# A change to a kernel

A Trainium2 kernel in raw Bass for eight cores. Each change is traced through the code before it is run; then its result is given, and at the end why.

## The inputs

The reference program's inputs, by name, type and shape, before any split over the cores:

~~~text
dense_ctx: float32 [512, 16]
ids: int32 [512, 64]
tbl_0: float32 [12500, 16]
tbl_1: float32 [1000, 16]
tbl_2: float32 [1000, 16]
tbl_3: float32 [125000, 16]
tbl_4: float32 [12500, 16]
tbl_5: float32 [1250, 16]
tbl_6: float32 [12500, 16]
tbl_7: float32 [125000, 16]
tbl_8: float32 [1000, 16]
tbl_9: float32 [1250, 16]
tbl_10: float32 [125000, 16]
tbl_11: float32 [12500, 16]
tbl_12: float32 [1250, 16]
tbl_13: float32 [125000, 16]
tbl_14: float32 [1250, 16]
tbl_15: float32 [1000, 16]
tbl_16: float32 [1250, 16]
tbl_17: float32 [1250, 16]
tbl_18: float32 [12500, 16]
tbl_19: float32 [1000, 16]
tbl_20: float32 [12500, 16]
tbl_21: float32 [12500, 16]
tbl_22: float32 [12500, 16]
tbl_23: float32 [125000, 16]
tbl_24: float32 [1250, 16]
tbl_25: float32 [12500, 16]
tbl_26: float32 [125000, 16]
tbl_27: float32 [1000, 16]
tbl_28: float32 [1250, 16]
tbl_29: float32 [1000, 16]
tbl_30: float32 [125000, 16]
tbl_31: float32 [1250, 16]
tbl_32: float32 [125000, 16]
tbl_33: float32 [12500, 16]
tbl_34: float32 [125000, 16]
tbl_35: float32 [1000, 16]
tbl_36: float32 [1250, 16]
tbl_37: float32 [1000, 16]
tbl_38: float32 [12500, 16]
tbl_39: float32 [12500, 16]
tbl_40: float32 [1250, 16]
tbl_41: float32 [125000, 16]
tbl_42: float32 [125000, 16]
tbl_43: float32 [12500, 16]
tbl_44: float32 [1250, 16]
tbl_45: float32 [1000, 16]
tbl_46: float32 [12500, 16]
tbl_47: float32 [125000, 16]
tbl_48: float32 [12500, 16]
tbl_49: float32 [1000, 16]
tbl_50: float32 [125000, 16]
tbl_51: float32 [12500, 16]
tbl_52: float32 [12500, 16]
tbl_53: float32 [1000, 16]
tbl_54: float32 [12500, 16]
tbl_55: float32 [1250, 16]
tbl_56: float32 [1000, 16]
tbl_57: float32 [1000, 16]
tbl_58: float32 [1000, 16]
tbl_59: float32 [1250, 16]
tbl_60: float32 [12500, 16]
tbl_61: float32 [1250, 16]
tbl_62: float32 [1250, 16]
tbl_63: float32 [1000, 16]
W_top1: float32 [400, 512]
b_top1: float32 [512]
W_top2: float32 [512, 256]
b_top2: float32 [256]
W_top3: float32 [256, 1]
L0_rec_W0: float32 [4096, 128]
L0_rec_W1: float32 [8192, 128]
L0_rec_W2: float32 [8192, 128]
~~~

## The kernel

This version passes the check below. Parts that the changes do not touch are left out, as marked.

~~~python
from contextlib import ExitStack
import numpy as np
import concourse.bass as bass
from concourse import mybir
ALU = mybir.AluOpType
ACT = mybir.ActivationFunctionType
AX = mybir.AxisListType
F32 = mybir.dt.float32
F32R = mybir.dt.float32r
I32 = mybir.dt.int32
CORES = 8
P = 128
B = 512
S = B // CORES
F = 64
D = 16
N = 128
TS = P // D
TILES = S // TS
H1, H2 = 512, 256
BLOCK = 32
GROUPS = [[0], [1], [2, 3], [4, 5], [6, 7]]
NG = len(GROUPS)
GROUP_OF = {t: g for g, tiles in enumerate(GROUPS) for t in tiles}
WIDE = max(len(tiles) for tiles in GROUPS) * P
WIDTH = [len(tiles) * P for tiles in GROUPS]
LOOKUPS = [len(tiles) * TS // 2 for tiles in GROUPS]
LOOKUP0 = [sum(LOOKUPS[:g]) for g in range(NG)]
TURN = 4
NT0 = BLOCK // 2 + 1
WARMUP = 7
TURN_LEAD = 2
TURNED = [1, 2, 3, 4, 8, 12, 16]
ZBUFS = 12
POOL_PRODUCTS = [[] for _ in GROUPS]
Z_INDEX = {}
# ... lines 37 to 39 left out
POOL_Z = [sum(len(POOL_PRODUCTS[h]) for h in range(g)) for g in range(NG + 1)]
DVE_Z = [g * NT0 - POOL_Z[g] for g in range(NG + 1)]
QUAD = 4
QUADS = F // QUAD
SLOTS = TILES * QUADS
YBANKS = 5
TMPS = 6
ROLES = [
    "DDFPPDPVPDPPDPPP",
    "FPDPPPDPPDPPDPVD",
    "FDPDPVPDPDPDPDPD",
    "FDPDPVPDPDPDPDPD",
    "FDPDPVPDPDPDPDPD",
    "FDPDPVPDPDPDQDQD",
    "FDPDPDQDPDQDQDDD",
    "FPDPDQQDQQQDDDDD",
]
ROLE = "".join(ROLES)
FIRST_D = [t * QUADS + ROLES[t].index("D") for t in range(TILES)]
ADD_LAG = 3
CHUNKS = 8
CH = F // CHUNKS
AHEAD = 3
WHOLE_QUADS = 11
EARLY = -1
HIGH_AT = [-1, 0, 1, 3, 4, 6, 8, 9]
LOW_AT = [1, 3, 14, 18, 20, 7, 9, 11]
HIGH_ORDER = sorted(range(CHUNKS), key=lambda c: HIGH_AT[c])
LOW_ORDER = sorted(range(CHUNKS), key=lambda c: LOW_AT[c])
HIGH0_AFTER = 0
BASE1_AT = 2
W0_SUM_AT = 8
def spread(g, head, tail):
    first, last = GROUPS[g - 1][0] * QUADS + head, (GROUPS[g - 1][-1] + 1) * QUADS - tail
    return [first + j * (last - first) // (STEPS - 1) for j in range(STEPS)]
L0_LAG = 5
STEPS = NT0 + L0_LAG
HEAD = [None, 4, 1, 5, 0]
TAIL = [None, 5, 5, 5, 5]
STEP_SLOT = [None] + [spread(g, HEAD[g], TAIL[g]) for g in range(1, NG)]
POOL_LEAD = 2
POOL_PRODUCTS_AT = {}
for g in range(1, NG):
    for n in POOL_PRODUCTS[g]:
        POOL_PRODUCTS_AT.setdefault(STEP_SLOT[g][n] - POOL_LEAD, []).append((g, n))
HALVES = 5
HALVES_SLOT = [None] + [GROUPS[g][0] * QUADS - HALVES for g in range(1, NG)]
XT_AT = [None, 3, 0, 5, 0]
XT_SLOT = [None] + [GROUPS[g - 1][0] * QUADS + XT_AT[g] for g in range(1, NG)]
FOLD_FROM = [5] * (TILES - 1) + [3]
H1_SLOT = [10] * (TILES - 1) + [8]
G_SLOT = [15] * (TILES - 1) + [11]
BD_SLOT = [12] * (TILES - 2) + [2, 2]
SH = S // 2
LIN1_BANK = [None, 3, 4, 0]
LIN1_SLOT = {SLOTS - 2: 1, SLOTS - 1: 2}
G_LAST_BANK = [1, 2]
NARROW = SLOTS - 2
L2_FROM = 122
L2_STEP = 11
L2_SECOND = F // 2
COLS = P // SH
LATE_LOOKUPS = [(2, k) for k in range(LOOKUPS[2])]
LOOKUP_FROM = {3: 6, 4: 32}
LOOKUP_STEP = 2
LOOKUP_SLOT = {}
# ... lines 106 to 108 left out
EARLY_LOOKUPS = [(g, k) for g in range(2) for k in range(LOOKUPS[g])]
def acc_ops():
    ops = [(k, 0, k) for k in range(SLOTS) if ROLE[k] == "D"]
    ops += [(v_slot(k), 1, k) for k in range(SLOTS) if ROLE[k] == "V"]
    return [k for _, _, k in sorted(ops)]
def v_slot(k):
    t = k // QUADS
    return min(k + (ADD_LAG if t < TILES - 1 else 1), (t + 1) * QUADS - 1)
ACC_INDEX = {k: e for e, k in enumerate(acc_ops())}
ACT_QUADS = [k for k in range(SLOTS) if ROLE[k] != "D"]
ACT_INDEX = {k: e for e, k in enumerate(ACT_QUADS)}
SECOND = [t * QUADS + ROLES[t].index("P") for t in range(TILES)]
POOL_QUADS = [k for k in range(SLOTS) if ROLE[k] == "P" and k not in SECOND]
CHAIN = {k: 1 if k // QUADS >= TILES - 2 else sum(m // QUADS == k // QUADS and m < k for m in POOL_QUADS) % 2 for k in POOL_QUADS}
CHAIN_INDEX = {k: sum(m < k and CHAIN[m] == CHAIN[k] for m in POOL_QUADS) for k in POOL_QUADS}
SUM_QUADS = [k for k in range(SLOTS) if ROLE[k] == "Q"]
SUM_INDEX = {k: e for e, k in enumerate(SUM_QUADS)}
TMP_QUADS = [k for k in range(SLOTS) if ROLE[k] in "PVQ" and k not in SECOND]
TMP_INDEX = {k: e for e, k in enumerate(TMP_QUADS)}
CHUNKS_AT = {}
for c in range(CHUNKS):
    CHUNKS_AT.setdefault(min(k for k in range(WHOLE_QUADS, 2 * QUADS) if k % QUADS * QUAD // CH == c), []).append(c)
L2_FIELDS = {s: range(min(F, (s - L2_FROM) * L2_STEP), min(F, (s - L2_FROM + 1) * L2_STEP)) for s in range(L2_FROM, SLOTS)}
L2_LATE = range(min(F, max(0, SLOTS - L2_FROM) * L2_STEP), F)
W2_SLOT, W2_STEP, W2_LATE = 24, 5, 7
TOP_SLOT, TOP_STEP = 101, 3
def accs_by(t):
    return sum(k < t * QUADS for k in ACC_INDEX)
def adds_by(t, chain):
    return sum(k < t * QUADS and CHAIN[k] == chain for k in POOL_QUADS)
def sums_by(t):
    return sum(k < t * QUADS for k in SUM_QUADS)
def acts_by(t):
    return sum(k < t * QUADS for k in ACT_QUADS)
def tower(nc, tables, ids, mask, mask2, eye, eye2, eye4, w0a, w0b, w1, w2, dense, wt1, wt1d, bt1, wt2, bt2, wt3, y):
    with ExitStack() as ctx:
        def sb(name, shape, dt=F32):
            return ctx.enter_context(nc.sbuf_tensor(name, shape, dt))
        def psum(name, shape):
            return ctx.enter_context(nc.psum_tensor(name, shape, F32))
        def sem(name):
            return ctx.enter_context(nc.semaphore(name))
# ... lines 151 to 159 left out
        xa = sb("xa", [P, 2, WIDE])
        xb = sb("xb", [P, 2, WIDE])
# ... lines 162 to 165 left out
        w1_lo = sb("w1_lo", [P, F * N], F32R)
        w2_sb = sb("w2_sb", [P, F, N])
        gbuf = sb("gbuf", [P, F, S])
        z = sb("z", [P, ZBUFS, WIDE])
        h0_hi = sb("h0_hi", [P, 2, WIDE], F32R)
        h0_lo = sb("h0_lo", [P, 2, WIDE], F32R)
        xs = sb("xs", [P, TILES, F])
        xs_hi = sb("xs_hi", [P, TILES, F], F32R)
        xs_lo = sb("xs_lo", [P, TILES, F], F32R)
        bd_hi = sb("bd_hi", [P, 2, TS // 2, F], F32R)
        bd_lo = sb("bd_lo", [P, 2, TS // 2, F], F32R)
        acc_d = sb("acc_d", [P, 2, QUAD * N])
        acc_p = sb("acc_p", [P, 2, 2, QUAD * N])
        tmp = sb("tmp", [P, TMPS, QUAD * N])
# ... lines 180 to 186 left out
        dense_t = sb("dense_t", [P, S])
# ... lines 188 to 191 left out
        l0bank = psum("l0bank", [P, 512])
        gx = psum("gx", [P, 512])
        small = psum("small", [P, 512])
# ... lines 195 to 207 left out
        w2_in = sem("w2_in")
        top_in = sem("top_in")
        select_ready = sem("select_ready")
        selected = sem("selected")
        base_act = sem("base_act")
        base1_act = sem("base1_act")
        base_dve = sem("base_dve")
        base_in = [None, None] + [sem(f"base_in{g}") for g in range(2, NG)]
        turned = sem("turned")
        z_ready = sem("z_ready")
        z_pool = sem("z_pool")
        z_used = sem("z_used")
        h0_whole_ready = sem("h0_whole_ready")
        h0_hi_ready = sem("h0_hi_ready")
        h0_lo_ready = sem("h0_lo_ready")
        h0_summed = sem("h0_summed")
        xt_ready = sem("xt_ready")
# ... lines 225 to 230 left out
        act_quad = sem("act_quad")
        acc_half = sem("acc_half")
        pool_add = [sem("pool_add0"), sem("pool_add1")]
        pool_sum = sem("pool_sum")
        fold = sem("fold")
        bd_ready = sem("bd_ready")
        g_ready = sem("g_ready")
        g_taken = sem("g_taken")
        g_taken_last = sem("g_taken_last")
        l2_ready = sem("l2_ready")
        h2part_ready = sem("h2part_ready")
# ... lines 242 to 256 left out
        wt1d_sb = w0_flat[:, 3 * H1:3 * H1 + P]
        wt2_sb, wt3_sb, hid1, hid2, h2part = (
            z_flat[:, a:b].rearrange("p (k f) -> p k f", f=f) for a, b, f in
            ((0, 1024, H2), (1024, 1152, P), (1152, 1408, S), (1408, 1536, P), (1536, 1792, N)))
        wt3_sb, hid2 = wt3_sb[:, 0, :], hid2[:, 0, :]
        bt2_sb = z_flat[0:1, 1792:1792 + H2]
        W0_PARTS = [(1, 6), (6, 11), (11, NT0 - 1)]
        l0acc, xt, xt0 = l0bank[:, 0:WIDE], l0bank[:, WIDE:], yq[:, YBANKS - 1, 0:F]
        xa_out, xb_out = gx[:, 0:P], small[:, 0:P]
        xa_first, xb_first = [gx[:, 0:F], small[:, 0:F]], [yq[:, 1, 0:F], yq[:, 2, 0:F]]
        select_a, select_b = tmp[:, TMPS - 1, 0:P], tmp[:, TMPS - 1, P:2 * P]
        g_halves = [gx[:, 0:TS // 2 * F], small[:, 512 - TS // 2 * F:]]
        l2_out = [l0bank[:, 0:N], l0bank[:, N:2 * N]]
        g_last = [yq[:, bank, 0:TS // 2 * F] for bank in G_LAST_BANK]
        lin1_out = [gx[:, 0:S]] + [yq[:, bank, 0:S] for bank in LIN1_BANK[1:]]
        h2_out, lin2_out, y_out_bank = l0bank[:, 2 * N:2 * N + S], small[:, 512 - P:], yq[0:1, G_LAST_BANK[1], 0:S]
        sum_last = yq[:, G_LAST_BANK[0], 512 - TS:]
        dense_rows = [slice(m * BLOCK, m * BLOCK + D) for m in range(H1 // P)]
# ... lines 275 to 280 left out
        TOP_LOADED = 16 * (len(large_loads) + len(small_loads))
        block = ctx.enter_context(nc.Block())
        def raw_cols(g, rows):
            k = LOOKUP0[g]
            return raw[rows, k:k + LOOKUPS[g], :].rearrange("p k d -> p (k d)")
        def base_pieces(g):
            half, buf = WIDTH[g] // 2, g % 2
            pieces = []
            for h in range(2):
                cols, r0 = slice(h * half, (h + 1) * half), h * F
                pieces += [(xa[0:F, buf, cols], raw_cols(g, slice(r0, r0 + F))),
                           (xb[0:F, buf, cols], raw_cols(g, slice(r0, r0 + F))),
                           (xa[F:P, buf, cols], raw_cols(g, slice(r0, r0 + F))),
                           (xb[F:F + BLOCK, buf, cols], raw_cols(g, slice(r0 + BLOCK, r0 + F))),
                           (xb[F + BLOCK:P, buf, cols], raw_cols(g, slice(r0, r0 + BLOCK)))]
            return pieces
        def wait_product(engine, g, n):
            if n in POOL_PRODUCTS[g]:
                engine.wait_ge(z_pool, Z_INDEX[g, n] + 1)
            else:
                engine.wait_ge(z_ready, Z_INDEX[g, n] + 1)
        def make_product(engine, nc_engine, g, n, done):
            a, b = (0, TURN) if n == NT0 - 1 else (n // TURN, n % TURN)
            cols, zi = slice(0, WIDTH[g]), g * NT0 + n
            if n > 0 or g > 0:
                engine.wait_ge(turned, g * len(TURNED) + sum(m <= n for m in TURNED))
            if zi >= ZBUFS:
                engine.wait_ge(z_used, zi - ZBUFS + 1)
            in_a = xa_turned[:, a - 1, cols] if a else xa[:, g % 2, cols]
            in_b = xb_turned[:, b - 1, cols] if b else xb[:, g % 2, cols]
            nc_engine.tensor_tensor(z[:, zi % ZBUFS, cols], in_a, in_b, ALU.mult).then_inc(done, 1)
        def wait_base(engine, g):
            if g == 0:
                engine.wait_ge(base_act, 2)
                engine.wait_ge(base_dve, 2)
            elif g == 1:
                engine.wait_ge(base1_act, 2)
            else:
                engine.wait_ge(base_in[g], 16 * 10)
        def every_other_pair(ap, odd):
            return ap.rearrange("p (a b m) n -> p a b (m n)", b=2, m=2)[:, :, odd, :]
        def quads(sl):
            return sl.rearrange("p (m n) -> p m n", n=N)
        @block.sync
        def _(sp):
# ... lines 326 to 334 left out
            for c in range(CHUNKS):
# ... lines 336 to 338 left out
                if c == 0:
                    sp.dma_start(mask_sb[:], mask).then_inc(masks_in, 16)
                    sp.dma_start(half_mask[:], mask2).then_inc(masks_in, 16)
            def bring_base(g):
                sp.wait_ge(looked_up[g], 16 * LOOKUPS[g])
                sp.wait_ge(z_ready, DVE_Z[g - 1])
                if POOL_Z[g - 1] > 0:
                    sp.wait_ge(z_pool, POOL_Z[g - 1])
                sp.wait_ge(xt_ready, g - 1)
                for out, in_ in base_pieces(g):
                    sp.dma_start(out, in_).then_inc(base_in[g], 16)
            bring_base(2)
            sp.wait_ge(y_ready, WHOLE_QUADS)
            sp.wait_ge(w1_hi_ready, CHUNKS)
            sp.wait_ge(w1_lo_ready, len(LOW_ORDER))
            bring_base(3)
            for e in range(2 * CHUNKS):
                if e == W2_LATE:
                    bring_base(4)
                c = e // 2 * CH
                sp.wait_ge(y_ready, W2_SLOT + e * W2_STEP)
                sp.dma_start(every_other_pair(w2_sb[:, c:c + CH, :], e % 2), every_other_pair(w2[:, c:c + CH, :], e % 2)).then_inc(w2_in, 16)
            sp.wait_ge(z_used, NG * NT0)
            for out, in_ in small_loads:
                sp.dma_start(out, in_).then_inc(top_in, 16)
            for e, (out, in_) in enumerate(large_loads):
                sp.wait_ge(y_ready, TOP_SLOT + e * TOP_STEP)
                sp.dma_start(out, in_).then_inc(top_in, 16)
            sp.wait_ge(y_in_sbuf, 1)
            sp.dma_start(y, y_sb[:]).then_inc(y_out, 16)
# ... lines 369 to 371 left out
            def lookup(g, k):
                col = LOOKUP0[g] + k
                nc.gpsimd.indirect_dma_start(out=raw[:, col, :], out_offset=None, in_=tables,
                                             in_offset=bass.IndirectOffsetOnAxis(ap=idx[:, col:col + 1], axis=0)
                                             ).then_inc(looked_up[g], 16)
# ... lines 377 to 390 left out
            def add(k):
                t = k // QUADS
                chain = CHAIN[k]
                pool.wait_ge(act_quad, ACT_INDEX[k] + 1)
                if CHAIN_INDEX[k] > 0:
                    pool.wait_ge(pool_add[chain], 16 * CHAIN_INDEX[k])
                nc.gpsimd.dma_start(acc_p[:, t % 2, chain, :], tmp[:, TMP_INDEX[k] % TMPS, :], accum_op=ALU.add
                                    ).then_inc(pool_add[chain], 16)
            def pool_sum_quad(k):
                acc = acc_p[:, k // QUADS % 2, 0, :]
                pool.wait_ge(act_quad, ACT_INDEX[k] + 1)
                pool.wait_ge(pool_add[0], 16 * adds_by(k // QUADS + 1, 0))
                if SUM_INDEX[k] > 0:
                    pool.wait_ge(pool_sum, SUM_INDEX[k])
                nc.gpsimd.tensor_tensor(acc, acc, tmp[:, TMP_INDEX[k] % TMPS, :], ALU.add).then_inc(pool_sum, 1)
# ... lines 406 to 432 left out
        def _(act):
            def copy(out, in_, done):
                nc.scalar.activation(out, in_, ACT.Copy).then_inc(done, 1)
            def w1_high(c):
                act.wait_ge(w1_in[c], 16)
                copy(w1_hi[:, c * CH * N:(c + 1) * CH * N], stage[c].rearrange("p i n -> p (i n)"), w1_hi_ready)
            def high(g):
                act.wait_ge(z_used, (g + 1) * NT0)
                if g >= 2:
                    act.wait_ge(y_ready, (GROUPS[g - 2][-1] + 1) * QUADS)
                copy(h0_hi[:, g % 2, 0:WIDTH[g]], l0acc[:, 0:WIDTH[g]], h0_hi_ready)
            def x_out(g):
                act.wait_ge(xt_ready, g + 1)
                n = len(GROUPS[g])
                tiles, x = slice(GROUPS[g][0], GROUPS[g][0] + n), (xt[:, 0:n * F] if g > 0 else xt0).rearrange("p (t i) -> p t i", i=F)
                copy(xs[:, tiles, :], x, xs_ready)
                act.wait_ge(xs_ready, g + 1)
                copy(xs_hi[:, tiles, :], xs[:, tiles, :], xs_hi_ready)
            def scale(k):
                t, q = k // QUADS, k % QUADS
                if ROLE[k] == "F" or k == SECOND[t]:
                    act.wait_ge(xs_ready, GROUP_OF[t] + 1)
                    if t >= 2:
                        act.wait_ge(fold, 4 * (t - 2) + 2)
                    out = acc_p[:, t % 2, 0 if ROLE[k] == "F" else 1, :]
                else:
                    m = TMP_INDEX[k]
                    if m >= TMPS:
                        before = TMP_QUADS[m - TMPS]
                        if ROLE[before] == "P":
                            act.wait_ge(pool_add[CHAIN[before]], 16 * (CHAIN_INDEX[before] + 1))
                        elif ROLE[before] == "Q":
                            act.wait_ge(pool_sum, SUM_INDEX[before] + 1)
                        else:
                            act.wait_ge(acc_half, 2 * ACC_INDEX[before] + 2)
                    out = tmp[:, m % TMPS, :]
                act.wait_ge(y_ready, k + 1)
                for m in range(QUAD):
                    i = q * QUAD + m
                    ins = nc.scalar.activation(out[:, m * N:(m + 1) * N], yq[:, k % YBANKS, m * N:(m + 1) * N], ACT.Copy,
                                               scale=xs[:, t, i:i + 1])
                ins.then_inc(act_quad, 1)
            def g_out(t):
                act.wait_ge(g_ready, t + 1)
                for half in range(2):
                    s0 = t * TS + half * TS // 2
                    copy(gbuf[:, :, s0:s0 + TS // 2].rearrange("p i s -> p s i"), g_halves[half].rearrange("p (s i) -> p s i", i=F),
                         g_taken)
            def g_out_last(first, last):
                s0 = (TILES - 1) * TS
                copy(gbuf[:, first:last, s0:s0 + TS // 2].rearrange("p i s -> p s i"),
                     g_last[0].rearrange("p (s i) -> p s i", i=F)[:, :, first:last], g_taken)
            def h1_high(t):
                act.wait_ge(fold, 4 * t + 4)
                if t >= 2:
                    act.wait_ge(g_ready, t - 1)
                copy(h1_hi[:, t % 2, :], h1[:, t % 2, :], h1_hi_ready)
            act.wait_ge(ident_in, 16)
            for r0 in (0, F):
                rows, mid, end = slice(r0, r0 + F), r0 + BLOCK, r0 + F
                copy(select_a[rows, 0:F], ident[rows, r0:end], select_ready)
                copy(select_a[rows, F:P], ident[rows, r0:end], select_ready)
                copy(select_b[rows, 0:F], ident[rows, r0:end], select_ready)
                copy(select_b[rows, F:F + BLOCK], ident[rows, mid:end], select_ready)
                copy(select_b[rows, F + BLOCK:P], ident[rows, r0:mid], select_ready)
            for h in range(2):
                act.wait_ge(selected, 1 + h)
                copy(xa[:, 0, h * F:(h + 1) * F], xa_first[h], base_act)
            x_out(0)
            for e, c in enumerate(HIGH_ORDER):
                if e == HIGH0_AFTER:
                    act.wait_ge(z_used, NT0)
                    copy(h0_whole[:], l0acc[:, 0:P], h0_whole_ready)
                    high(0)
                if HIGH_AT[c] == EARLY:
                    w1_high(c)
            for s in range(SLOTS):
                t, q = s // QUADS, s % QUADS
                for c in HIGH_ORDER:
                    if HIGH_AT[c] == s:
                        w1_high(c)
                if s == BASE1_AT:
                    act.wait_ge(selected, 7)
                    copy(xa[:, 1, 0:P], xa_out, base1_act)
                    act.wait_ge(selected, 8)
                    copy(xb[:, 1, 0:P], xb_out, base1_act)
                for g in range(1, NG):
                    if s == XT_SLOT[g] + 1:
                        x_out(g)
                if ROLE[s] != "D":
                    scale(s)
                if t >= 1 and q == H1_SLOT[t]:
                    h1_high(t - 1)
                if t >= 2 and q == 0:
                    g_out(t - 2)
# ... lines 528 to 530 left out
                if s == (TILES - 1) * QUADS + G_SLOT[TILES - 1] + 1:
                    g_out(TILES - 2)
                    copy(h1sum[:, 0:S - TS], small[:, 0:S - TS], h1sum_part)
            act.wait_ge(l2_ready, 1)
            copy(h2part[:, 0, :], l2_out[0], h2part_ready)
            act.wait_ge(g_ready, TILES)
            g_out_last(0, L2_SECOND)
            g_out_last(L2_SECOND, F)
            copy(h1sum[:, S - TS:], sum_last, h2sum_ready)
            act.wait_ge(l2_ready, 2)
            copy(h2part[:, 1, :], l2_out[1], h2part_ready)
            act.wait_ge(top_in, TOP_LOADED)
            for m in range(0, H1 // P, 2):
                act.wait_ge(lin1, m + 1)
                nc.scalar.activation(hid1[:, m, :], lin1_out[m], ACT.Relu, bias=bt1_sb[:, m:m + 1]).then_inc(hid1_act, 1)
        @block.vector
        def _(dve):
            def w0_add(part):
                a, b = W0_PARTS[part]
                dve.wait_ge(w0_in[part], 32)
                nc.vector.tensor_tensor(w0[:, a:b, :], w0[:, a:b, :], w0b_sb[:, a - 1:b - 1, :], ALU.add).then_inc(w0_sum[part], 1)
            def w1_low(c):
                cols = slice(c * CH * N, (c + 1) * CH * N)
                dve.wait_ge(w1_hi_ready, HIGH_ORDER.index(c) + 1)
                nc.vector.tensor_tensor(w1_lo[:, cols], stage[c].rearrange("p i n -> p (i n)"), w1_hi[:, cols].bitcast(F32),
                                        ALU.subtract).then_inc(w1_lo_ready, 1)
            def turn(g, n):
                cols = slice(0, WIDTH[g])
                if n < TURN:
                    out, in_, by = xb_turned[:, n - 1, cols], xb[:, g % 2, cols], n
                elif n == NT0 - 1:
                    out, in_, by = xb_turned[:, TURN - 1, cols], xb[:, g % 2, cols], n
                else:
                    out, in_, by = xa_turned[:, n // TURN - 1, cols], xa[:, g % 2, cols], -n
                nc.vector.stream_shuffle(out, in_, [(u + by) % BLOCK for u in range(BLOCK)]).then_inc(turned, 1)
            def product(g, n):
                if n == 0:
                    wait_base(dve, g)
                    if g >= 1 and POOL_Z[g] > 0:
                        dve.wait_ge(z_pool, POOL_Z[g])
                    for first in range(1, TURN_LEAD):
                        turn(g, first)
                if n not in POOL_PRODUCTS[g]:
                    make_product(dve, nc.vector, g, n, z_ready)
                if n + TURN_LEAD in TURNED:
                    turn(g, n + TURN_LEAD)
            def low(g):
                cols = slice(0, WIDTH[g])
                dve.wait_ge(h0_hi_ready, g + 1)
                nc.vector.tensor_tensor(h0_lo[:, g % 2, cols], l0acc[:, cols], h0_hi[:, g % 2, cols].bitcast(F32),
                                        ALU.subtract).then_inc(h0_lo_ready, 1)
                first = GROUPS[g][0] * TS
                nc.vector.tensor_reduce(h0sum[:, first:first + WIDTH[g] // D], l0acc[:, cols].rearrange("p (s d) -> p s d", d=D),
                                        AX.X, ALU.add).then_inc(h0_summed, 1)
            def h1_low(t):
                dve.wait_ge(h1_hi_ready, t + 1)
                nc.vector.tensor_tensor(h1_lo[:, t % 2, :], h1[:, t % 2, :], h1_hi[:, t % 2, :].bitcast(F32),
                                        ALU.subtract).then_inc(h1_lo_ready, 1)
            def accumulate(k):
# ... lines 590 to 592 left out
                if k >= NARROW:
                    for m in range(QUAD):
                        i, cols = q * QUAD + m, slice(m % 2 * N, (m % 2 + 1) * N)
                        if m == 0:
                            dve.wait_ge(fold, 4 * t + 3)
                        if m % 2 == 0:
                            dve.wait_ge(acc_half, 2 * e + m // 2)
                        ins = nc.vector.scalar_tensor_tensor(out=acc[:, cols], in0=yq[:, k % YBANKS, m * N:(m + 1) * N],
                                                             scalar=xs[:, t, i:i + 1], in1=acc[:, cols], op0=ALU.mult, op1=ALU.add)
                        if m % 2 == 1:
                            ins.then_inc(acc_half, 1)
                    return
                if NARROW - 2 <= k < NARROW:
                    dve.wait_ge(fold, 4 * t + 3 - (NARROW - k))
                if k == FIRST_D[t]:
                    dve.wait_ge(xs_ready, GROUP_OF[t] + 1)
                    if t >= 2:
                        dve.wait_ge(fold, 4 * (t - 1))
                    nc.vector.tensor_tensor(quads(acc), quads(yq[:, k % YBANKS, :]),
                                            xs[:, t, q * QUAD:(q + 1) * QUAD].unsqueeze(2).to_broadcast([P, QUAD, N]),
                                            ALU.mult).then_inc(acc_half, 2)
                    return
                for m in range(QUAD):
                    i, cols = q * QUAD + m, slice(m * N, (m + 1) * N)
                    if m % 2 == 0:
                        dve.wait_ge(acc_half, 2 * e - 1 + m // 2)
                    ins = nc.vector.scalar_tensor_tensor(out=acc[:, cols], in0=yq[:, k % YBANKS, cols], scalar=xs[:, t, i:i + 1],
                                                         in1=acc[:, cols], op0=ALU.mult, op1=ALU.add)
                    if m % 2 == 1:
                        ins.then_inc(acc_half, 1)
            def add(k):
                e, acc = ACC_INDEX[k], acc_d[:, (k // QUADS) % 2, :]
                dve.wait_ge(act_quad, ACT_INDEX[k] + 1)
                dve.wait_ge(acc_half, 2 * e)
                nc.vector.tensor_tensor(acc, acc, tmp[:, TMP_INDEX[k] % TMPS, :], ALU.add).then_inc(acc_half, 2)
            def fold_step(t, step):
                acc = acc_d[:, t % 2, :]
                if step < 2:
                    if step == 0:
                        dve.wait_ge(acc_half, 2 * accs_by(t + 1))
                        dve.wait_ge(act_quad, acts_by(t + 1))
                    else:
                        dve.wait_ge(fold, 4 * t + 1)
                    dve.wait_ge(pool_add[step], 16 * adds_by(t + 1, step))
                    if step == 0 and sums_by(t + 1) > 0:
                        dve.wait_ge(pool_sum, sums_by(t + 1))
                    nc.vector.tensor_tensor(acc, acc, acc_p[:, t % 2, step, :], ALU.add).then_inc(fold, 1)
                elif step == 2:
                    dve.wait_ge(fold, 4 * t + 2)
                    nc.vector.tensor_tensor(acc[:, 0:2 * N], acc[:, 0:2 * N], acc[:, 2 * N:4 * N], ALU.add).then_inc(fold, 1)
                else:
                    dve.wait_ge(fold, 4 * t + 3)
                    if t >= 2:
                        dve.wait_ge(g_ready, t - 1)
                    nc.vector.tensor_tensor(h1[:, t % 2, :], acc[:, 0:N], acc[:, N:2 * N], ALU.add).then_inc(fold, 1)
            def fold_last(step):
                t = TILES - 1
                acc = acc_d[:, t % 2, :]
                if step == 0:
                    dve.wait_ge(acc_half, 2 * (ACC_INDEX[NARROW - 3] + 1))
                    dve.wait_ge(act_quad, ACT_INDEX[SECOND[t]] + 1)
                    dve.wait_ge(pool_add[1], 16 * adds_by(TILES, 1))
                    nc.vector.tensor_tensor(acc, acc, acc_p[:, t % 2, 1, :], ALU.add).then_inc(fold, 1)
                elif step == 1:
                    dve.wait_ge(acc_half, 2 * (ACC_INDEX[NARROW - 2] + 1))
                    dve.wait_ge(pool_sum, len(SUM_QUADS))
                    nc.vector.tensor_tensor(acc, acc, acc_p[:, t % 2, 0, :], ALU.add).then_inc(fold, 1)
                elif step == 2:
                    dve.wait_ge(fold, 4 * t + 2)
                    dve.wait_ge(acc_half, 2 * (ACC_INDEX[NARROW - 1] + 1))
                    nc.vector.tensor_tensor(acc[:, 0:2 * N], acc[:, 0:2 * N], acc[:, 2 * N:4 * N], ALU.add).then_inc(fold, 1)
                else:
                    dve.wait_ge(acc_half, 2 * accs_by(TILES))
                    dve.wait_ge(g_ready, t - 1)
                    nc.vector.tensor_tensor(h1_hi[:, t % 2, :], acc[:, 0:N], acc[:, N:2 * N], ALU.add).then_inc(h1_hi_ready, 1)
                    nc.vector.tensor_tensor(h1[:, t % 2, :], acc[:, 0:N], acc[:, N:2 * N], ALU.add).then_inc(fold, 1)
            nc.vector.memset(acc_d[:, 0, :], 0.0).then_inc(warmup_ready, 1)
            nc.vector.memset(ones[:], 1.0).then_inc(ones_ready, 1)
            w0_add(0)
            w0_add(1)
            for h in range(2):
                dve.wait_ge(selected, 3 + h)
                nc.vector.tensor_copy(xb[:, 0, h * F:(h + 1) * F], xb_first[h]).then_inc(base_dve, 1)
            for n in range(NT0):
                if n == W0_SUM_AT:
# ... lines 678 to 683 left out
            for s in range(SLOTS):
# ... lines 685 to 689 left out
                    accumulate(s)
                for k in range(t * QUADS, s + 1):
                    if ROLE[k] == "V" and v_slot(k) == s:
                        add(k)
                if t >= 1 and 0 <= q - FOLD_FROM[t] < 4:
                    fold_step(t - 1, q - FOLD_FROM[t])
                if NARROW - 3 <= s < NARROW:
                    fold_last(s - NARROW + 3)
                if t >= 1 and q == H1_SLOT[t] + 1:
                    h1_low(t - 1)
                for g in range(1, NG):
                    for j in range(STEPS):
                        if s == STEP_SLOT[g][j] and j < NT0:
                            product(g, j)
                    if s == HALVES_SLOT[g]:
                        low(g)
            fold_last(3)
            dve.wait_ge(fold, 4 * TILES)
            h1_low(TILES - 1)
            dve.wait_ge(g_ready, TILES)
            s0 = S - TS // 2
            for first, last in ((0, L2_SECOND), (L2_SECOND, F)):
                nc.vector.tensor_copy(gbuf[:, first:last, s0:S].rearrange("p i s -> p s i"),
                                      g_last[1].rearrange("p (s i) -> p s i", i=F)[:, :, first:last]).then_inc(g_taken_last, 1)
            dve.wait_ge(h2turned, 1)
            nc.vector.tensor_copy(h2sum[:], h2_out).then_inc(h2sum_ready, 1)
            dve.wait_ge(top_in, TOP_LOADED)
            for m in range(1, H1 // P, 2):
                dve.wait_ge(lin1, m + 1)
                nc.vector.tensor_scalar(hid1[:, m, :], lin1_out[m], bt1_sb[:, m:m + 1], 0.0, ALU.add, ALU.max).then_inc(hid1_dve, 1)
            dve.wait_ge(lin2, 1)
            nc.vector.scalar_tensor_tensor(out=hid2, in0=lin2_out, scalar=0.0, in1=wt3_sb, op0=ALU.max, op1=ALU.mult,
                                           accum_out=y_half[:]).then_inc(y_half_ready, 1)
            dve.wait_ge(lin3, 1)
            nc.vector.tensor_copy(y_sb[:], y_out_bank).then_inc(y_in_sbuf, 1)
        @block.tensor
        def _(pe):
            def select_rows(g):
                pe.wait_ge(looked_up[g], 16 * LOOKUPS[g])
                if g == 0:
                    for outs, select in ((xa_first, select_a), (xb_first, select_b)):
                        for h in range(2):
                            rows = slice(h * F, (h + 1) * F)
                            nc.tensor.matmul(outs[h], select[rows, :], raw_cols(g, rows), start=True, stop=True).then_inc(selected, 1)
                    return
                for h in range(2):
                    rows, cols = slice(h * F, (h + 1) * F), slice(h * F, (h + 1) * F)
                    if h == 1:
                        pe.wait_ge(selected, 4 * g + 2)
                    for out, select in ((xa_out, select_a), (xb_out, select_b)):
                        nc.tensor.matmul(out[:, cols], select[rows, :], raw_cols(g, rows), start=True, stop=True).then_inc(selected, 1)
            def turn_x(g):
                if g == 0:
                    pe.wait_ge(base_act, 2)
                    nc.tensor.transpose(xt0, xa[0:F, 0, 0:P], ident[0:F, 0:F]).then_inc(xt_ready, 1)
                    return
                if g == 1:
                    pe.wait_ge(base1_act, 2)
                elif g > 1:
                    pe.wait_ge(base_in[g], 16 * 10)
                pe.wait_ge(h0_lo_ready, g)
                pe.wait_ge(h0_summed, g)
                for j in range(len(GROUPS[g])):
                    ins = nc.tensor.transpose(xt[:, j * F:(j + 1) * F], xa[0:F, g % 2, j * P:(j + 1) * P], ident[0:F, 0:F])
                ins.then_inc(xt_ready, 1)
            def contract(g, n):
                zi, out = g * NT0 + n, l0acc[:, 0:WIDTH[g]]
                if n == 0 and g > 0:
                    pe.wait_ge(xs_ready, g + 1)
                first, last = n == 0, n == NT0 - 1
                wait_product(pe, g, n)
                nc.tensor.matmul(out, w0[:, n, :], z[:, zi % ZBUFS, 0:WIDTH[g]], start=first, stop=last).then_inc(z_used, 1)
            def bank_free(k):
                if ROLE[k] == "D":
                    pe.wait_ge(acc_half, 2 * ACC_INDEX[k] + 2)
                else:
                    pe.wait_ge(act_quad, ACT_INDEX[k] + 1)
            def l2_free():
                pe.wait_ge(h0_summed, NG)
                pe.wait_ge(xs_ready, NG)
                pe.wait_ge(w2_in, 32 * CHUNKS)
                pe.wait_ge(g_taken, TILES)
            def quad(k):
                t, q = k // QUADS, k % QUADS
# ... lines 774 to 796 left out
            def layer2(half, i):
                rows = slice(i % COLS * SH, (i % COLS + 1) * SH)
                ins = nc.tensor.matmul(l2_out[half][rows, :], gbuf[:, i, half * SH:(half + 1) * SH], w2_sb[:, i, :],
                                       start=(i < COLS), stop=(i >= F - COLS))
                if i == F - 1:
                    ins.then_inc(l2_ready, 1)
            def h2_turn(half):
                pe.wait_ge(h2part_ready, half + 1)
                ins = nc.tensor.matmul(h2_out[:, half * SH:(half + 1) * SH], h2part[:, half, :], ident4[:], start=True, stop=True)
                if half == 1:
                    ins.then_inc(h2turned, 1)
            def lin1_h1(m):
                nc.tensor.matmul(lin1_out[m], wt1_sb[:, 1, m * P:(m + 1) * P], h1sum[:], start=False, stop=False)
            def g_product(t):
                pe.wait_ge(h1_hi_ready, t + 1)
                pe.wait_ge(bd_ready, 2 * (t + 1))
                out = g_halves
                if t == TILES - 1:
                    out = g_last
                elif t >= 1:
                    pe.wait_ge(g_taken, 2 * t)
                terms = ((h1_hi, bd_hi), (h1_hi, bd_lo), (h1_lo, bd_hi))
                for e, (left, right) in enumerate(terms):
                    if left is h1_lo:
                        pe.wait_ge(h1_lo_ready, t + 1)
                    for half in range(2):
                        rows = slice(half * P // 2, (half + 1) * P // 2)
                        nc.tensor.matmul(out[half], left[rows, t % 2, :], right[rows, t % 2].rearrange("p s i -> p (s i)"),
                                         start=(e == 0), stop=(e == len(terms) - 1))
                nc.tensor.matmul(sum_last if t == TILES - 1 else small[:, t * TS:(t + 1) * TS], h1[:, t % 2, :], mask_sb[:], start=True, stop=True).then_inc(g_ready, 1)
            def lin1_h0(m):
                if m == 0:
                    pe.wait_ge(g_taken, 2 * TILES - 2)
                else:
                    bank_free(SLOTS - 1 - (SLOTS - 1 - LIN1_BANK[m]) % YBANKS)
                nc.tensor.matmul(lin1_out[m], wt1_sb[:, 0, m * P:(m + 1) * P], h0sum[:], start=True, stop=False)
# ... lines 833 to 844 left out
            for s in range(SLOTS):
                t, q = s // QUADS, s % QUADS
                quad(s)
                if t >= 1 and q == G_SLOT[t]:
                    g_product(t - 1)
                for g in range(1, NG):
                    if g == 1 and s == BASE1_AT:
                        select_rows(g)
                    if s == XT_SLOT[g]:
                        turn_x(g)
                    for j in range(L0_LAG, STEPS):
                        if s == STEP_SLOT[g][j]:
                            contract(g, j - L0_LAG)
                for i in L2_FIELDS.get(s, ()):
                    if i == 0:
                        l2_free()
                    layer2(0, i)
                if s in LIN1_SLOT:
                    pe.wait_ge(top_in, TOP_LOADED)
                    lin1_h0(LIN1_SLOT[s])
            if len(L2_LATE) == F:
                l2_free()
            for i in L2_LATE:
                layer2(0, i)
            all_m = range(H1 // P)
            for m in all_m:
                if m not in LIN1_SLOT.values():
                    lin1_h0(m)
            for m in all_m:
                nc.tensor.matmul(lin1_out[m], wt1d_sb[dense_rows[m], :], dense_t[dense_rows[m], :], start=False, stop=False)
            pe.wait_ge(ones_ready, 1)
            pe.wait_ge(h1sum_part, 1)
            for half in range(H2 // P):
                nc.tensor.matmul(lin2_out[half * S:(half + 1) * S, :], ones[:], bt2_sb[:, half * P:(half + 1) * P],
                                 start=True, stop=False)
            for bank in G_LAST_BANK:
                bank_free(SLOTS - 1 - (SLOTS - 1 - bank) % YBANKS)
            g_product(TILES - 1)
            h2_turn(0)
            for i in range(F):
                if i % L2_SECOND == 0:
                    pe.wait_ge(g_taken, 2 * TILES - 1 + i // L2_SECOND)
                    pe.wait_ge(g_taken_last, 1 + i // L2_SECOND)
                layer2(1, i)
            pe.wait_ge(h1sum_part, 1)
            pe.wait_ge(h2sum_ready, 1)
            for m in range(2):
                lin1_h1(m)
            h2_turn(1)
            for m in range(2, H1 // P):
                lin1_h1(m)
            pe.wait_ge(h2sum_ready, 2)
            for m in all_m:
                nc.tensor.matmul(lin1_out[m], wt1_sb[:, 2, m * P:(m + 1) * P], h2sum[:], start=False, stop=True).then_inc(lin1, 1)
            for n in all_m:
                if n % 2 == 0:
# ... lines 901 to 907 left out
            pe.wait_ge(y_half_ready, 1)
            nc.tensor.matmul(y_out_bank, y_half[:], ident2[:], start=True, stop=True).then_inc(lin3, 1)
def kernel(**inputs):
    import concourse.bacc as _bacc
# ... lines 912 to 922 left out
    w0 = a["L0_rec_W0"]
    def by_rows(w, rows):
        return np.ascontiguousarray(w.reshape(-1, rows, w.shape[-1]).transpose(1, 0, 2))
    mask = (np.arange(P)[:, None] // D == np.arange(TS)).astype(np.float32)
# ... lines 927 to 939 left out
    for core in range(CORES):
        rows = slice(core * S, (core + 1) * S)
# ... lines 942 to 949 left out
    args = [nc.dram_tensor(n, x.shape, mybir.dt.from_np(x.dtype), kind="ExternalInput").ap() for n, x in maps[0].items()]
    args.append(nc.dram_tensor("y_dram", (1, S), F32, kind="ExternalOutput").ap())
# ... lines 952 to 955 left out
~~~

## The check

Each version is built for the chip and then run in the instruction-level simulator with its race detector on. The run must end, and the outputs must be finite and agree with the reference within bounds. A version can fail by a data race, a semaphore race, a deadlock, NaN or inf, wrong values, a read of memory that it has not written, or a refusal by the build. The simulator fills memory that was never written with NaN and refuses most reads of bytes that still belong to an earlier tile.

## Change 1, to the kernel above

~~~diff
--- before.py
+++ after.py
@@ -45,14 +45,14 @@
 YBANKS = 5
 TMPS = 6
 ROLES = [
-    "DDFPPDPVPDPPDPPP",
-    "FPDPPPDPPDPPDPVD",
+    "DDFPPDPVPDPVDPDP",
+    "FPDPDPDPPDPVDPVD",
     "FDPDPVPDPDPDPDPD",
     "FDPDPVPDPDPDPDPD",
     "FDPDPVPDPDPDPDPD",
     "FDPDPVPDPDPDQDQD",
     "FDPDPDQDPDQDQDDD",
-    "FPDPDQQDQQQDDDDD",
+    "FQDQDQVDQQVDDDDD",
 ]
 ROLE = "".join(ROLES)
 FIRST_D = [t * QUADS + ROLES[t].index("D") for t in range(TILES)]
@@ -67,14 +67,14 @@
 HIGH_ORDER = sorted(range(CHUNKS), key=lambda c: HIGH_AT[c])
 LOW_ORDER = sorted(range(CHUNKS), key=lambda c: LOW_AT[c])
 HIGH0_AFTER = 0
-BASE1_AT = 2
+BASE_AT = [None, 2, 11, 35]
 W0_SUM_AT = 8
 def spread(g, head, tail):
     first, last = GROUPS[g - 1][0] * QUADS + head, (GROUPS[g - 1][-1] + 1) * QUADS - tail
     return [first + j * (last - first) // (STEPS - 1) for j in range(STEPS)]
 L0_LAG = 5
 STEPS = NT0 + L0_LAG
-HEAD = [None, 4, 1, 5, 0]
+HEAD = [None, 4, -1, 5, 0]
 TAIL = [None, 5, 5, 5, 5]
 STEP_SLOT = [None] + [spread(g, HEAD[g], TAIL[g]) for g in range(1, NG)]
 POOL_LEAD = 2
@@ -84,7 +84,7 @@
         POOL_PRODUCTS_AT.setdefault(STEP_SLOT[g][n] - POOL_LEAD, []).append((g, n))
 HALVES = 5
 HALVES_SLOT = [None] + [GROUPS[g][0] * QUADS - HALVES for g in range(1, NG)]
-XT_AT = [None, 3, 0, 5, 0]
+XT_AT = [None, 3, -1, 5, 0]
 XT_SLOT = [None] + [GROUPS[g - 1][0] * QUADS + XT_AT[g] for g in range(1, NG)]
 FOLD_FROM = [5] * (TILES - 1) + [3]
 H1_SLOT = [10] * (TILES - 1) + [8]
@@ -92,7 +92,6 @@
 BD_SLOT = [12] * (TILES - 2) + [2, 2]
 SH = S // 2
 LIN1_BANK = [None, 3, 4, 0]
-LIN1_SLOT = {SLOTS - 2: 1, SLOTS - 1: 2}
 G_LAST_BANK = [1, 2]
 NARROW = SLOTS - 2
 L2_FROM = 122
@@ -117,9 +116,9 @@
 ACC_INDEX = {k: e for e, k in enumerate(acc_ops())}
 ACT_QUADS = [k for k in range(SLOTS) if ROLE[k] != "D"]
 ACT_INDEX = {k: e for e, k in enumerate(ACT_QUADS)}
-SECOND = [t * QUADS + ROLES[t].index("P") for t in range(TILES)]
+SECOND = [t * QUADS + ROLES[t].index("P") if "P" in ROLES[t] else None for t in range(TILES)]
 POOL_QUADS = [k for k in range(SLOTS) if ROLE[k] == "P" and k not in SECOND]
-CHAIN = {k: 1 if k // QUADS >= TILES - 2 else sum(m // QUADS == k // QUADS and m < k for m in POOL_QUADS) % 2 for k in POOL_QUADS}
+CHAIN = {k: 1 if k // QUADS == TILES - 2 else sum(m // QUADS == k // QUADS and m < k for m in POOL_QUADS) % 2 for k in POOL_QUADS}
 CHAIN_INDEX = {k: sum(m < k and CHAIN[m] == CHAIN[k] for m in POOL_QUADS) for k in POOL_QUADS}
 SUM_QUADS = [k for k in range(SLOTS) if ROLE[k] == "Q"]
 SUM_INDEX = {k: e for e, k in enumerate(SUM_QUADS)}
@@ -132,6 +131,8 @@
 L2_LATE = range(min(F, max(0, SLOTS - L2_FROM) * L2_STEP), F)
 W2_SLOT, W2_STEP, W2_LATE = 24, 5, 7
 TOP_SLOT, TOP_STEP = 101, 3
+def accs_through(slot):
+    return sum((v_slot(k) if ROLE[k] == "V" else k) <= slot for k in ACC_INDEX)
 def accs_by(t):
     return sum(k < t * QUADS for k in ACC_INDEX)
 def adds_by(t, chain):
@@ -169,6 +170,7 @@
         z = sb("z", [P, ZBUFS, WIDE])
         h0_hi = sb("h0_hi", [P, 2, WIDE], F32R)
         h0_lo = sb("h0_lo", [P, 2, WIDE], F32R)
+        select = sb("select", [P, 2, P])
         xs = sb("xs", [P, TILES, F])
         xs_hi = sb("xs_hi", [P, TILES, F], F32R)
         xs_lo = sb("xs_lo", [P, TILES, F], F32R)
@@ -211,8 +213,10 @@
         selected = sem("selected")
         base_act = sem("base_act")
         base1_act = sem("base1_act")
+        base2_act = sem("base2_act")
+        base3_act = sem("base3_act")
         base_dve = sem("base_dve")
-        base_in = [None, None] + [sem(f"base_in{g}") for g in range(2, NG)]
+        base_in = [None] * 4 + [sem(f"base_in{g}") for g in range(4, NG)]
         turned = sem("turned")
         z_ready = sem("z_ready")
         z_pool = sem("z_pool")
@@ -262,9 +266,9 @@
         bt2_sb = z_flat[0:1, 1792:1792 + H2]
         W0_PARTS = [(1, 6), (6, 11), (11, NT0 - 1)]
         l0acc, xt, xt0 = l0bank[:, 0:WIDE], l0bank[:, WIDE:], yq[:, YBANKS - 1, 0:F]
-        xa_out, xb_out = gx[:, 0:P], small[:, 0:P]
+        xa_out, xb_out = gx[:, 0:WIDE], small[:, 512 - WIDE:]
         xa_first, xb_first = [gx[:, 0:F], small[:, 0:F]], [yq[:, 1, 0:F], yq[:, 2, 0:F]]
-        select_a, select_b = tmp[:, TMPS - 1, 0:P], tmp[:, TMPS - 1, P:2 * P]
+        select_a, select_b = select[:, 0, :], select[:, 1, :]
         g_halves = [gx[:, 0:TS // 2 * F], small[:, 512 - TS // 2 * F:]]
         l2_out = [l0bank[:, 0:N], l0bank[:, N:2 * N]]
         g_last = [yq[:, bank, 0:TS // 2 * F] for bank in G_LAST_BANK]
@@ -315,6 +319,10 @@
                 engine.wait_ge(base_dve, 2)
             elif g == 1:
                 engine.wait_ge(base1_act, 2)
+            elif g == 2:
+                engine.wait_ge(base2_act, 2)
+            elif g == 3:
+                engine.wait_ge(base3_act, 2)
             else:
                 engine.wait_ge(base_in[g], 16 * 10)
         def every_other_pair(ap, odd):
@@ -347,11 +355,9 @@
                 sp.wait_ge(xt_ready, g - 1)
                 for out, in_ in base_pieces(g):
                     sp.dma_start(out, in_).then_inc(base_in[g], 16)
-            bring_base(2)
             sp.wait_ge(y_ready, WHOLE_QUADS)
             sp.wait_ge(w1_hi_ready, CHUNKS)
             sp.wait_ge(w1_lo_ready, len(LOW_ORDER))
-            bring_base(3)
             for e in range(2 * CHUNKS):
                 if e == W2_LATE:
                     bring_base(4)
@@ -487,6 +493,12 @@
                 if t >= 2:
                     act.wait_ge(g_ready, t - 1)
                 copy(h1_hi[:, t % 2, :], h1[:, t % 2, :], h1_hi_ready)
+            def rows_out(g, done):
+                cols = slice(0, WIDTH[g])
+                act.wait_ge(selected, 4 * g + 3)
+                copy(xa[:, g % 2, cols], xa_out[:, cols], done)
+                act.wait_ge(selected, 4 * g + 4)
+                copy(xb[:, g % 2, cols], xb_out[:, cols], done)
             act.wait_ge(ident_in, 16)
             for r0 in (0, F):
                 rows, mid, end = slice(r0, r0 + F), r0 + BLOCK, r0 + F
@@ -508,17 +520,21 @@
                     w1_high(c)
             for s in range(SLOTS):
                 t, q = s // QUADS, s % QUADS
+                for g in range(1, NG):
+                    if s == XT_SLOT[g] + 1:
+                        x_out(g)
                 for c in HIGH_ORDER:
                     if HIGH_AT[c] == s:
                         w1_high(c)
-                if s == BASE1_AT:
-                    act.wait_ge(selected, 7)
-                    copy(xa[:, 1, 0:P], xa_out, base1_act)
-                    act.wait_ge(selected, 8)
-                    copy(xb[:, 1, 0:P], xb_out, base1_act)
-                for g in range(1, NG):
-                    if s == XT_SLOT[g] + 1:
-                        x_out(g)
+                if s == BASE_AT[1]:
+                    rows_out(1, base1_act)
+                if s == BASE_AT[2]:
+                    act.wait_ge(z_ready, DVE_Z[1])
+                    rows_out(2, base2_act)
+                if s == BASE_AT[3]:
+                    act.wait_ge(z_ready, DVE_Z[2])
+                    act.wait_ge(xt_ready, 2)
+                    rows_out(3, base3_act)
                 if ROLE[s] != "D":
                     scale(s)
                 if t >= 1 and q == H1_SLOT[t]:
@@ -602,8 +618,8 @@
                         if m % 2 == 1:
                             ins.then_inc(acc_half, 1)
                     return
-                if NARROW - 2 <= k < NARROW:
-                    dve.wait_ge(fold, 4 * t + 3 - (NARROW - k))
+                if k == NARROW - 1:
+                    dve.wait_ge(fold, 4 * t + 2)
                 if k == FIRST_D[t]:
                     dve.wait_ge(xs_ready, GROUP_OF[t] + 1)
                     if t >= 2:
@@ -649,17 +665,12 @@
                 t = TILES - 1
                 acc = acc_d[:, t % 2, :]
                 if step == 0:
-                    dve.wait_ge(acc_half, 2 * (ACC_INDEX[NARROW - 3] + 1))
-                    dve.wait_ge(act_quad, ACT_INDEX[SECOND[t]] + 1)
-                    dve.wait_ge(pool_add[1], 16 * adds_by(TILES, 1))
-                    nc.vector.tensor_tensor(acc, acc, acc_p[:, t % 2, 1, :], ALU.add).then_inc(fold, 1)
+                    dve.wait_ge(acc_half, 2 * accs_through(NARROW - 2))
+                    dve.wait_ge(pool_sum, len(SUM_QUADS))
+                    nc.vector.tensor_tensor(acc, acc, acc_p[:, t % 2, 0, :], ALU.add).then_inc(fold, 2)
                 elif step == 1:
-                    dve.wait_ge(acc_half, 2 * (ACC_INDEX[NARROW - 2] + 1))
-                    dve.wait_ge(pool_sum, len(SUM_QUADS))
-                    nc.vector.tensor_tensor(acc, acc, acc_p[:, t % 2, 0, :], ALU.add).then_inc(fold, 1)
-                elif step == 2:
                     dve.wait_ge(fold, 4 * t + 2)
-                    dve.wait_ge(acc_half, 2 * (ACC_INDEX[NARROW - 1] + 1))
+                    dve.wait_ge(acc_half, 2 * accs_through(NARROW - 1))
                     nc.vector.tensor_tensor(acc[:, 0:2 * N], acc[:, 0:2 * N], acc[:, 2 * N:4 * N], ALU.add).then_inc(fold, 1)
                 else:
                     dve.wait_ge(acc_half, 2 * accs_by(TILES))
@@ -693,8 +704,8 @@
                         add(k)
                 if t >= 1 and 0 <= q - FOLD_FROM[t] < 4:
                     fold_step(t - 1, q - FOLD_FROM[t])
-                if NARROW - 3 <= s < NARROW:
-                    fold_last(s - NARROW + 3)
+                if NARROW - 2 <= s < NARROW:
+                    fold_last(s - NARROW + 2)
                 if t >= 1 and q == H1_SLOT[t] + 1:
                     h1_low(t - 1)
                 for g in range(1, NG):
@@ -703,7 +714,7 @@
                             product(g, j)
                     if s == HALVES_SLOT[g]:
                         low(g)
-            fold_last(3)
+            fold_last(2)
             dve.wait_ge(fold, 4 * TILES)
             h1_low(TILES - 1)
             dve.wait_ge(g_ready, TILES)
@@ -732,8 +743,11 @@
                             rows = slice(h * F, (h + 1) * F)
                             nc.tensor.matmul(outs[h], select[rows, :], raw_cols(g, rows), start=True, stop=True).then_inc(selected, 1)
                     return
+                if g == 3:
+                    pe.wait_ge(g_taken, 2)
+                half = WIDTH[g] // 2
                 for h in range(2):
-                    rows, cols = slice(h * F, (h + 1) * F), slice(h * F, (h + 1) * F)
+                    rows, cols = slice(h * F, (h + 1) * F), slice(h * half, (h + 1) * half)
                     if h == 1:
                         pe.wait_ge(selected, 4 * g + 2)
                     for out, select in ((xa_out, select_a), (xb_out, select_b)):
@@ -745,7 +759,11 @@
                     return
                 if g == 1:
                     pe.wait_ge(base1_act, 2)
-                elif g > 1:
+                elif g == 2:
+                    pe.wait_ge(base2_act, 2)
+                elif g == 3:
+                    pe.wait_ge(base3_act, 2)
+                else:
                     pe.wait_ge(base_in[g], 16 * 10)
                 pe.wait_ge(h0_lo_ready, g)
                 pe.wait_ge(h0_summed, g)
@@ -848,7 +866,7 @@
                 if t >= 1 and q == G_SLOT[t]:
                     g_product(t - 1)
                 for g in range(1, NG):
-                    if g == 1 and s == BASE1_AT:
+                    if g < len(BASE_AT) and s == BASE_AT[g]:
                         select_rows(g)
                     if s == XT_SLOT[g]:
                         turn_x(g)
@@ -859,17 +877,17 @@
                     if i == 0:
                         l2_free()
                     layer2(0, i)
-                if s in LIN1_SLOT:
-                    pe.wait_ge(top_in, TOP_LOADED)
-                    lin1_h0(LIN1_SLOT[s])
             if len(L2_LATE) == F:
                 l2_free()
             for i in L2_LATE:
                 layer2(0, i)
             all_m = range(H1 // P)
+            pe.wait_ge(top_in, TOP_LOADED)
             for m in all_m:
-                if m not in LIN1_SLOT.values():
-                    lin1_h0(m)
+                lin1_h0(m)
+            for bank in G_LAST_BANK:
+                bank_free(SLOTS - 1 - (SLOTS - 1 - bank) % YBANKS)
+            g_product(TILES - 1)
             for m in all_m:
                 nc.tensor.matmul(lin1_out[m], wt1d_sb[dense_rows[m], :], dense_t[dense_rows[m], :], start=False, stop=False)
             pe.wait_ge(ones_ready, 1)
@@ -877,10 +895,6 @@
             for half in range(H2 // P):
                 nc.tensor.matmul(lin2_out[half * S:(half + 1) * S, :], ones[:], bt2_sb[:, half * P:(half + 1) * P],
                                  start=True, stop=False)
-            for bank in G_LAST_BANK:
-                bank_free(SLOTS - 1 - (SLOTS - 1 - bank) % YBANKS)
-            g_product(TILES - 1)
-            h2_turn(0)
             for i in range(F):
                 if i % L2_SECOND == 0:
                     pe.wait_ge(g_taken, 2 * TILES - 1 + i // L2_SECOND)
@@ -890,6 +904,7 @@
             pe.wait_ge(h2sum_ready, 1)
             for m in range(2):
                 lin1_h1(m)
+            h2_turn(0)
             h2_turn(1)
             for m in range(2, H1 // P):
                 lin1_h1(m)
~~~

### Trace

**Step 1. The hunks in order.**
- `ROLES` rows 0, 1 and 7: quads move from P to V, D or Q; tile 7 has no P.
- `BASE_AT = [None, 2, 11, 35]`; `HEAD[2]` and `XT_AT[2]` become -1; `LIN1_SLOT` goes.
- `SECOND` may hold None; `CHAIN` is 1 only in tile 6; `accs_through` is new.
- `select` is a new SBUF buffer; `select_a/b` leave `tmp[:, 5]`.
- `base2_act`, `base3_act` are new; `base_in` exists only for group 4.
- `xa_out` = `gx[:, 0:256]`, `xb_out` = `small[:, 256:512]`.
- SP loses `bring_base(2)` and `bring_base(3)`.
- ACT gains `rows_out`, and `x_out` moves ahead of `w1_high`.
- `fold_last` has three steps; the first increments `fold` by 2.
- PE: `select_rows` for groups 1 to 3, `turn_x` waits, all `lin1_h0` after the slots, `g_product(7)` earlier, `h2_turn(0)` after `layer2(1, ...)`.

**Step 2. Do the roles and indices agree?** Tile 7 is F112, Q113, D114, Q115, D116, Q117, V118, D119, Q120, Q121, V122, D123 to D127. `v_slot` gives 119 and 123; both are D slots, and `acc_ops` sorts D before V, as DVE issues them. Tile 0 puts V7 at 10 and V11 at 14; tile 1 puts V27 at 30 and V30 at 31. `k == SECOND[t]` with None is False, so tile 7 never writes chain 1, and `fold_last` no longer reads it. Chain 0 of tile 7 gets F112 first. `pool_sum_quad` waits on `act_quad` for a later quad, which covers F112. Parts of the pool loop are left out.

**Step 3. Does `fold` still count?** For t = 7, steps up to tile 6 leave 28. `fold_last(0)` at s=124 waits for `accs_through(124)` and all Q sums, then gives 30. `accumulate(125)` waits for `4 * t + 2` = 30. `fold_last(1)` at s=125 waits for 30 and for quad 125, giving 31. Quad 126 (NARROW) waits for 31. `fold_last(2)` falls to the `else` and gives 32, which `4 * TILES` expects. The counts agree. The printed part of `accumulate` matches; its head is left out.

**Step 4. Is a tmp slot reused too early, or is there a cycle?** With a V six tmp quads back, `scale` waits for `acc_half` `2 * ACC_INDEX[before] + 2`. That add sits at most three slots after the V, while the reuser is at least six after, so the wait looks backwards. `tmp[:, 5]` now carries no selector, which removes a hazard.

**Step 5. Are the selection operands right?** For g=2, `LOOKUPS` is 8, so `raw_cols` is 8*16 = 128 wide and `half` = 128; the outputs are columns 0:128 and 128:256. For g=1 both are 64. Every output stays in one bank. `select` is filled by the ten ACT copies before group 0 uses it. `selected` runs 4, 8, 12, 16; `rows_out` waits for 7/8, 11/12 and 15/16, and the second row tile waits for `4 * g + 2`, keeping the two row tiles apart in each bank.

**Step 6. Who else uses `gx` and `small`?** `select_rows(2)` at s=11 follows `turn_x(1)` at s=3, which waits `base1_act` 2. `turn_x(2)` at s=15 waits `base2_act` 2 before `g_product(0)` at s=31. `select_rows(3)` at s=35 waits `g_taken` 2, so both copies of `g_out(0)` are done. `turn_x(3)` at s=37 waits `base3_act` 2 before `g_product(1)` at s=47. The h1 sums of tiles 0 to 6 lie in `small[:, 0:56]`, outside 256:512, and a start flag clears bits, not data.

**Step 7. Are `xa` and `xb` free when ACT rewrites them?** `rows_out(2)` waits `z_ready` `DVE_Z[1]`; `x_out(0)` on the same engine already waited for `xt_ready` 1. `rows_out(3)` waits `DVE_Z[2]` and `xt_ready` 2. The former `z_pool` wait is absent; `POOL_PRODUCTS` is initialised empty and its possible filling is left out. Group 2 products begin at 15, after ACT slot 11; group 3 at 37, after slot 35. `bring_base(4)` keeps all its waits. SP also keeps the W1 waits ahead of the W2 loads.

**Step 8. Early group 2 steps.** `turn_x(2)` at s=15 waits `h0_lo_ready` 2 and `h0_summed` 2 from DVE slot 11. The group 1 contraction ends at slot 11. `contract(2, 0)` at slot 17 waits `xs_ready` 3, supplied by ACT slot 16. There is no cycle in the printed lines.

**Step 9. The tail: lin1 and `g_product(7)`.** `bank_free` gives 123, 124, 125 for banks 3, 4, 0 and 126, 127 for banks 1, 2, all D. `lin1_h0(0)` waits `g_taken` 14, reached by ACT at s=124. `L2_FIELDS` covers 66 fields at 11 per slot, so `L2_LATE` is empty. `g_product(7)` writes yq banks, not `small`, so moving it before the `h1sum_part` wait is harmless.

**Step 10. What did the moved `h2_turn(0)` carry?** It holds `pe.wait_ge(h2part_ready, 1)`. That wait stood before `layer2(1, ...)`, which writes `l0bank[:, 128:256]` while ACT may read `l0bank[:, 0:128]` for `h2part[:, 0, :]`. Is that still ordered? `layer2(1, 0)` waits `g_taken` 15, from `g_out_last`, issued on ACT after the copy. The Trainium skill's PSUM page states that ScalarE's queue is strict FIFO, and this order rests on that. This side looks covered.

**Step 11. What does `h2_turn(0)` meet in its new place?** The order on PE is now: last `layer2(1, 63)` raises `l2_ready` to 2; `wait_ge(h2sum_ready, 1)`; `lin1_h1(0)`, `lin1_h1(1)`; `h2_turn(0)`; `h2_turn(1)`. On ACT: `copy(h1sum[:, S - TS:], sum_last, h2sum_ready)`, then `act.wait_ge(l2_ready, 2)`, then `copy(h2part[:, 1, :], l2_out[1], h2part_ready)`.

The ACT copy reads `l0bank[:, 128:256]` on all 128 partitions. `h2_turn(0)` writes `h2_out[:, 0:32]`, which is `l0bank[:, 256:288]`, on all 128 partitions. Both start from the same event, `l2_ready` 2. Does a wait separate them? `h2_turn(0)` waits only for `h2part_ready` 1, given by the first copy long before. `h2sum_ready` 1 comes from the ACT instruction ahead of the copy, so it does not cover it either. `h2part_ready` 2 is waited for only in `h2_turn(1)`, one matmul too late.

The columns are disjoint, but the bank and the quadrants are the same. The PSUM page of the Trainium skill says that a TensorE write and a ScalarE read of one bank and quadrant at once raise a collision, disjoint columns included, and that such accesses must be guarded by bank. Only two short matmuls into other banks lie between, so overlap with the ACT read is likely. In the old place `h2_turn(0)` ran before `layer2(1, ...)` and no ACT read of `l0bank` was open.

**Step 12. Weighing.** Roles, fold counts, selection operands and buffer reuse close on the printed lines. The fault is the unordered pair on `l0bank` in the tail: PE's `h2_turn(0)` write against ACT's read of `l2_out[1]`. Values would probably come out right if no collision were modelled, so a bank conflict is the expected first report. Left-out lines of `quad`, the pool loop and DVE leave some doubt. The forecast is a data race in the form of a PSUM bank conflict.

Verdict before the run: it fails with a data race (chance of passing: 10 in 100).

### Result

The version failed with a data race.

~~~text
PsumBankConflict: PSUM bank conflict (core 0): Activation READ(l0bank) and the earlier PE WRITE(l0bank) both use PSUM bank 5, partitions 0-31, and nothing orders them: the earlier instruction is PE instruction #675 and engine Activation is only synchronized with PE instructions through #672.
Prior Instruction I-2885 :  PE Matmult wait:S[h2part_ready]>=1 out=[dt.float32@l0bank_set+256:[[512, 128], [1, 32]]] in=[dt.float32@ident4_set:[[32, 128], [1, 32]], dt.float32@z_set+1536:[[3072, 128], [1, 128]]] start_tensor_calc=True stop_tensor_calc=True tile_size=(128, 128) tile_position=(0, 0) 
Current Instruction I-1019 : ACT Activation wait:S[l2_ready]>=2 out=[dt.float32@z_set+1664:[[3072, 128], [1, 128]]] in=[dt.float32@l0bank_set+128:[[512, 128], [1, 128]], 0, 1, 0] func=ActivationFunctionType.Copy  update:S[h2part_ready]++1
~~~

## Trying a fix

Step 11 found this fault. PE #675 is `h2_turn(0)`, writing `l0bank+256` after `h2part_ready` 1; ACT's read at `l0bank+128` waits only for `l2_ready` 2, likely #672. Moving `h2_turn(0)` set it off. Waiting for count 2 keeps its new place.

~~~diff
--- before.py
+++ after.py
@@ -820,5 +820,5 @@
                     ins.then_inc(l2_ready, 1)
             def h2_turn(half):
-                pe.wait_ge(h2part_ready, half + 1)
+                pe.wait_ge(h2part_ready, 2)
                 ins = nc.tensor.matmul(h2_out[:, half * SH:(half + 1) * SH], h2part[:, half, :], ident4[:], start=True, stop=True)
                 if half == 1:
~~~

Count 2 comes from ACT's second `h2part` copy, so both turns follow both reads of `l0bank`. That copy needs only `l2_ready` 2, already issued by PE in `layer2(1, 63)`, so no cycle arises. `layer2(1, 0)` remains ordered after the first copy by `g_taken` 15. DVE still adds to `h2sum_ready` only after `h2turned`. The remaining risk is a fault in the left-out last lines of PE, or wrong values that the stop hid. Chance of passing: 90 in 100.

The patched version passed the check.

The run confirms that waiting for `h2part_ready` 2 cures the fault for the checker; it was not run on a chip. Only `h2_turn(0)` gains order, and it gives up the overlap with ACT's second `h2part` copy, which was the fault. By the printed order its old place before the `layer2(1, i)` loop would also keep the two apart. Against "needs only `l2_ready` 2", that copy also stands in ACT's queue behind `g_ready` 8, a count PE has already raised. The left-out lines were named only as a risk.

## Why change 1 failed

The deciding rule, from the Trainium skill's PSUM page, goes by bank and quadrant: disjoint columns do not help. Before the change, PE issued `h2_turn(0)` ahead of the matmul that raises `l2_ready` to 2, so the second `h2part` copy started after it. A chip could be harmed wherever the two accesses overlap in time: the page gives `PSUM_COLLISION` and wrong read data.

The trace in hindsight. The forecast of the trace was right. Step 11 decided it.

False words:
- Step 1, "`CHAIN` is 1 only in tile 6": tiles 0 to 5 still alternate through `% 2`, for example quad 6 is chain 1.
- Step 1, "quads move from P to V, D or Q": in row 7, positions 6 and 10 go from Q to V.
- Step 9, "`L2_FIELDS` covers 66 fields": `min(F, ...)` caps it at 64, the last slot taking 9; `L2_LATE` is still empty.
- Step 11, "Both start from the same event, `l2_ready` 2": only the ACT copy waits for it; `h2_turn(0)` follows that matmul, the wait for `h2sum_ready` 1 and two other matmuls in PE order, and its own wait is for `h2part_ready` 1.

Steps 2, 3, 7 and 8 lean partly on left-out lines. Step 12's remark on values is a guess, not run. The patched version settles, for the checker, the doubts left about the role, fold and base changes. No second fault showed.

To carry over. When a matmul is moved on the PE queue past the matmul whose semaphore releases another engine's PSUM read, check by bank and quadrant, not by columns, that some wait still orders it against that read.
